# A change to a kernel

A Trainium2 kernel in Tile. Each change is traced through the code before it is run; then its result is given, and at the end why.

## The kernel

This version passes the check below. Parts that the changes do not touch are left out, as marked.

~~~python
from contextlib import ExitStack
import concourse.bass as bass
import concourse.tile as tile
from concourse import mybir
from concourse.bass import IndirectOffsetOnAxis
from concourse._compat import with_exitstack
F32 = mybir.dt.float32
I32 = mybir.dt.int32
AF = mybir.ActivationFunctionType
OP = mybir.AluOpType
AX = mybir.AxisListType
PSUM = bass.MemoryType.PSUM
DRAM = bass.MemoryType.DRAM
P = 128
EPS = 1e-5
# ... lines 16 to 20 left out
def general_path(ctx: ExitStack, tc: tile.TileContext, a: dict, out: bass.AP):
    nc = tc.nc
    N, D = a["x"].shape
    T = -(-N // P)
# ... lines 25 to 40 left out
    H, X = a["L0_ffn_att_src"].shape
# ... lines 42 to 45 left out
    PD = a["L1_gnn_Wp_T"].shape[1]
    NX = a["L1_ffn_eW1"].shape[0]
    S2 = a["L1_ffn_sW2"].shape[1]
    EH2 = a["L1_ffn_eW2"].shape[2]
    assert PD == P and S2 == P and a["L1_ffn_eW1"].shape[2] == P and X == 4 and NX == 4
    V, SC, TE, GP, SY = nc.vector, nc.scalar, nc.tensor, nc.gpsimd, nc.sync
# ... lines 52 to 56 left out
    V.tensor_scalar(ident, jp, 0.0, None, op0=OP.is_equal)
    before = const.tile([P, P], F32, name="before")
    V.tensor_scalar(before, jp, 0.0, None, op0=OP.is_lt)
# ... lines 60 to 63 left out
    def bcast_row(pool, name, ap):
        n = ap.shape[0]
        t = pool.tile([P, n], F32, name=name)
        SY.dma_start(t, bass.AP(tensor=ap.tensor, offset=ap.offset, ap=[[0, P], [1, n]]))
        return t
# ... lines 69 to 73 left out
    x_all = const.tile([P, T, D], F32, name="x_all")
    b_all = const.tile([P, T, D], F32, name="b_all")
# ... lines 76 to 85 left out
        for ps, tt, rows in node_parts(a["x"], b * TB, (b + 1) * TB):
            SY.dma_start(x_all[ps, tt, :], rows)
    y_dram = dram.tile([NP, D], F32, name="y_dram")
    hp_dram = dram.tile([NP, PD], F32, name="hp_dram")
# ... lines 90 to 104 left out
    def layer_norm(pool, t0, n):
        mv = pool.tile([P, n, 2], F32, name="ln_mv")
        for i in range(n):
            st = pool.tile([P, 6], F32, name="ln_st")
            V.bn_stats(st, x_all[:, t0 + i, :])
            V.bn_aggr(mv[:, i, :], st)
        rs = pool.tile([P, n], F32, name="ln_rs")
        V.tensor_scalar(rs, mv[:, :, 1], EPS, None, op0=OP.add)
        SC.activation(rs, rs, AF.Sqrt)
        V.reciprocal(rs, rs)
        xn = pool.tile([P, n, D], F32, name="ln_x")
        for i in range(n):
            V.tensor_scalar(
                xn[:, i, :], x_all[:, t0 + i, :], mv[:, i, 0:1], rs[:, i : i + 1],
                op0=OP.subtract, op1=OP.mult,
            )
        return xn
    def transposed(psum, dst, src, n=2):
        pt = psum.tile([P, n, P], F32, name="pt")
        for c in range(n):
            TE.transpose(pt[:, c, :], src[:, c * P : (c + 1) * P], ident)
        SC.activation(dst, pt.rearrange("p c k -> p (c k)"), AF.Copy)
# ... lines 127 to 133 left out
        V.tensor_scalar(g, f, 0.0, float(N), op0=OP.is_lt, op1=OP.mult)
# ... lines 135 to 142 left out
        V.tensor_scalar(neg, f, 0.0, None, op0=OP.is_lt)
# ... lines 144 to 163 left out
    def gather(dst, table, idx):
        GP.indirect_dma_start(
            out=dst, out_offset=None, in_=table[0:NP, :],
            in_offset=IndirectOffsetOnAxis(ap=idx, axis=0),
        )
    def scatter(table, idx, src, add=True):
# ... lines 170 to 181 left out
    src1 = edges.tile([P, T1], I32, name="src1")
    row1 = edges.tile([P, T1], I32, name="row1")
    ew = edges.tile([P, T1], F32, name="ew")
    load_edges(ew, a["edge_weight"], 0.0)
    with tc.tile_pool(name="ix", bufs=1) as ix:
# ... lines 187 to 191 left out
        dst1, bad1, away1 = destinations(edges, ix, raw_d, T1)
    groups1 = [(g, min(G, T1 - g)) for g in range(0, T1, G)]
    with (
        tc.tile_pool(name="w0", bufs=1) as wp,
        tc.tile_pool(name="n0", bufs=2) as wk,
        tc.tile_pool(name="pt0", bufs=3, space=PSUM) as pst,
        tc.tile_pool(name="p0", bufs=3, space=PSUM) as psm,
# ... lines 199 to 212 left out
                pm = psm.tile([P, 2, D], F32, name="pm")
# ... lines 214 to 218 left out
        tc.tile_pool(name="w1", bufs=1) as wp,
        tc.tile_pool(name="e1", bufs=2) as wk,
        tc.tile_pool(name="pr1", bufs=1, space=PSUM) as psr,
        tc.tile_pool(name="pt1", bufs=2, space=PSUM) as pst,
        tc.tile_pool(name="p1", bufs=2, space=PSUM) as psm,
# ... lines 224 to 249 left out
            eq = wk.tile([P, G, P], F32, name="eq")
# ... lines 251 to 262 left out
                ph = psm.tile([P, 2, D], F32, name="ph")
# ... lines 264 to 280 left out
    gate = att.tile([P, T, X], F32, name="gate")
    with tc.tile_pool(name="gat", bufs=1) as gat:
        rows0 = gat.tile([P, T, RW], F32, name="rows0")
        gtab = gat.tile([P, T, HX + 2 * H], F32, name="gtab")
        with (
            tc.tile_pool(name="w2", bufs=1) as wp,
            tc.tile_pool(name="n2", bufs=2) as wk,
            tc.tile_pool(name="pt2", bufs=2, space=PSUM) as pst,
# ... lines 289 to 314 left out
                    gt = wk.tile([P, D], F32, name="gt")
                    transposed(pst, gt, parts[0][:, i, 0:D])
                    pm = psm.tile([P, D], F32, name="pm")
# ... lines 318 to 324 left out
                pg = psm.tile([P, TB, HX], F32, name="pg")
# ... lines 326 to 356 left out
        tc.tile_pool(name="i3", bufs=1) as ip,
        tc.tile_pool(name="e3", bufs=2) as wk,
        tc.tile_pool(name="pr3", bufs=1, space=PSUM) as psr,
        tc.tile_pool(name="pe3", bufs=2, space=PSUM) as pse,
        tc.tile_pool(name="p3", bufs=2, space=PSUM) as psm,
    ):
        src2 = ip.tile([P, C2], I32, name="src2")
        at2 = ip.tile([P, C2], I32, name="at2")
        with tc.tile_pool(name="ix3", bufs=1) as ix:
# ... lines 366 to 373 left out
        GW = HX + 2 * H
# ... lines 375 to 388 left out
            eq = wk.tile([P, G, P], F32, name="eq")
# ... lines 390 to 393 left out
            off = wk.tile([P, G, P], F32, name="off")
# ... lines 395 to 432 left out
            pm = psm.tile([P, G, HX + H], F32, name="pm")
# ... lines 434 to 438 left out
    def route(pool, s, g):
        c = {}
        for j in range(4):
            for k in range(j + 1, 4):
                c[j, k] = pool.tile([P, T], F32, name=f"c{j}{k}")
                V.tensor_tensor(c[j, k], s[:, :, j], s[:, :, k], op=OP.is_ge)
        rank = pool.tile([P, T, 4], F32, name="rank")
        for k in range(4):
            V.memset(rank[:, :, k], float(3 - k))
            for j in range(4):
                if j < k:
                    V.tensor_add(rank[:, :, k], rank[:, :, k], c[j, k])
                elif j > k:
                    V.tensor_sub(rank[:, :, k], rank[:, :, k], c[k, j])
        sel = [pool.tile([P, T, 4], F32, name=f"sel{i}") for i in range(2)]
        top = [pool.tile([P, T], F32, name=f"top{i}") for i in range(2)]
        pick = pool.tile([P, T, 4], F32, name="pick")
        for i in range(2):
            V.tensor_scalar(sel[i], rank, float(i), None, op0=OP.is_equal)
            V.tensor_mul(pick, sel[i], s)
            V.tensor_reduce(top[i], pick, axis=AX.X, op=OP.add)
        V.tensor_sub(top[1], top[1], top[0])
        SC.activation(top[1], top[1], AF.Exp)
        V.tensor_scalar(top[0], top[1], 1.0, None, op0=OP.add)
        V.reciprocal(top[0], top[0])
        V.tensor_mul(top[1], top[1], top[0])
        for i in range(2):
            V.tensor_mul(sel[i], sel[i], top[i].unsqueeze(2).to_broadcast([P, T, 4]))
        V.tensor_add(g, sel[0], sel[1])
    with tc.tile_pool(name="n4", bufs=1) as wk:
# ... lines 469 to 506 left out
        V.tensor_reduce(mu, ag, axis=AX.X, op=OP.add)
# ... lines 508 to 511 left out
        V.tensor_reduce(mu, sq, axis=AX.X, op=OP.add)
# ... lines 513 to 518 left out
        score = wk.tile([P, T, X], F32, name="score")
# ... lines 520 to 522 left out
    BT = 4
    blocks = [(t, min(BT, T - t)) for t in range(0, T, BT)]
    def moving(t0, n, c):
        return b_all[:, t0 : t0 + n, c * P : (c + 1) * P]
    with (
        tc.tile_pool(name="w5", bufs=1) as wp,
        tc.tile_pool(name="n5", bufs=2) as wk,
        tc.tile_pool(name="ph5", bufs=3, space=PSUM) as psh,
        tc.tile_pool(name="py5", bufs=3, space=PSUM) as psy,
# ... lines 532 to 538 left out
        for t0, n in blocks:
# ... lines 540 to 542 left out
                    ph = psh.tile([P, BT, P], F32, name="ph")
# ... lines 544 to 552 left out
                    py = psy.tile([P, D], F32, name="py")
                    mm(py, lambda f: hh[:, f, i, :], lambda f: w2[e][:, f, :], NF)
                    yo = wk.tile([P, D], F32, name="yo")
# ... lines 556 to 561 left out
    with (
        tc.tile_pool(name="w6", bufs=1) as wp,
        tc.tile_pool(name="n6", bufs=2) as wk,
        tc.tile_pool(name="pt6", bufs=2, space=PSUM) as pst,
        tc.tile_pool(name="p6", bufs=2, space=PSUM) as psm,
# ... lines 567 to 582 left out
                pm = psm.tile([P, PD], F32, name="pm")
# ... lines 584 to 597 left out
        tc.tile_pool(name="e7", bufs=2) as wk,
        tc.tile_pool(name="pr7", bufs=2, space=PSUM) as psr,
        tc.tile_pool(name="p7", bufs=2, space=PSUM) as psm,
# ... lines 601 to 603 left out
            hg = wk.tile([P, G, PD], F32, name="hg", bufs=3)
# ... lines 605 to 613 left out
            eq = wk.tile([P, G, P], F32, name="eq")
# ... lines 615 to 632 left out
    with (
        tc.tile_pool(name="w8", bufs=1) as wp,
        tc.tile_pool(name="n8", bufs=2) as wk,
        tc.tile_pool(name="pt8", bufs=2, space=PSUM) as pst,
        tc.tile_pool(name="p8", bufs=2, space=PSUM) as psm,
# ... lines 638 to 641 left out
        gb = bcast_row(wp, "gb", a["L1_ffn_gb"])
        lg = wp.tile([P, T, NX], F32, name="lg")
# ... lines 644 to 656 left out
                gt = wk.tile([P, PD], F32, name="gt")
                transposed(pst, gt, parts[0][:, i, :], 1)
                pm = psm.tile([P, D], F32, name="pm")
# ... lines 660 to 662 left out
            pg = psm.tile([P, TB, NX], F32, name="pg")
# ... lines 664 to 672 left out
        V.tensor_reduce(m, lg, axis=AX.X, op=OP.max)
        V.tensor_sub(lg, lg, m.unsqueeze(2).to_broadcast([P, T, NX]))
        SC.activation(lg, lg, AF.Exp)
        V.tensor_reduce(m, lg, axis=AX.X, op=OP.add)
# ... lines 677 to 679 left out
    with (
        tc.tile_pool(name="w9", bufs=1) as wp,
        tc.tile_pool(name="n9", bufs=2) as wk,
        tc.tile_pool(name="ph9", bufs=3, space=PSUM) as psh,
        tc.tile_pool(name="py9", bufs=3, space=PSUM) as psy,
    ):
# ... lines 686 to 691 left out
        ew3 = wp.tile([EH2, NX, D], F32, name="ew3")
# ... lines 693 to 696 left out
        eb2 = wp.tile([EH2, NX], F32, name="eb2")
# ... lines 698 to 702 left out
        sb3 = bcast_row(wp, "sb3", a["L1_ffn_sb3"])
        eb3 = [bcast_row(wp, f"eb3_{e}", a["L1_ffn_eb3"][e]) for e in range(NX)]
        for t0, n in blocks:
            h1 = wk.tile([P, 2, BT, P], F32, name="h1")
            for f in range(2):
                ph = psh.tile([P, BT, P], F32, name="ph")
# ... lines 709 to 714 left out
            ph = psh.tile([P, BT, P], F32, name="ph")
            mm(ph[:, :n, :], lambda c: sw2[:, c, :], lambda c: h1[:, c, :n, :])
            SC.activation(h2[:, :n, :], ph[:, :n, :], AF.Relu, bias=sb2)
            g2 = wk.tile([EH2, NX, BT, P], F32, name="g2")
            for e in range(NX):
                g1 = wk.tile([P, BT, P], F32, name="g1")
                ph = psh.tile([P, BT, P], F32, name="ph")
                mm(ph[:, :n, :], lambda c: ew1[e][:, c, :], lambda c: moving(t0, n, c))
                SC.activation(g1[:, :n, :], ph[:, :n, :], AF.Relu, bias=eb1[:, e : e + 1])
                ph = psh.tile([P, BT, P], F32, name="ph")
# ... lines 725 to 728 left out
            for i in range(n):
                t = t0 + i
                py = psy.tile([P, D], F32, name="py")
                mm(py, lambda c: h2[:, i, :], lambda c: sw3[:, c, :], 1)
                yo = wk.tile([P, D], F32, name="yo")
                V.tensor_add(yo, py, sb3)
                V.tensor_add(x_all[:, t, :], x_all[:, t, :], yo)
                for e in range(NX):
                    py = psy.tile([P, D], F32, name="py")
                    mm(py, lambda c: g2[:, e, i, :], lambda c: ew3[:, e, :], 1)
                    yo = wk.tile([P, D], F32, name="yo")
# ... lines 740 to 748 left out
def kernel_body(ctx: ExitStack, tc: tile.TileContext, a: dict, out: bass.AP):
    nc = tc.nc
    N, D = a["x"].shape
    T = -(-N // P)
    NP = T * P
# ... lines 754 to 756 left out
    NB = T // TB
# ... lines 758 to 764 left out
    CW = 18
    WE = CW * P
    G = 8
    G1 = 6
    H, X = a["L0_ffn_att_src"].shape
    HX = H * X
    GW = HX + 2 * H
    HV = HX + H
    F = a["L0_ffn_W1"].shape[2]
    NF = F // P
    PD = a["L1_gnn_Wp_T"].shape[1]
    NX = a["L1_ffn_eW1"].shape[0]
    S2 = a["L1_ffn_sW2"].shape[1]
    EH2 = a["L1_ffn_eW2"].shape[2]
# ... lines 779 to 783 left out
    V, SC, TE, GP, SY = nc.vector, nc.scalar, nc.tensor, nc.gpsimd, nc.sync
# ... lines 785 to 789 left out
    with ExitStack() as fast:
        const = fast.enter_context(tc.tile_pool(name="const", bufs=1))
        dram = fast.enter_context(tc.tile_pool(name="dram", bufs=1, space=DRAM))
# ... lines 793 to 795 left out
        V.tensor_scalar(ident, jp, 0.0, None, op0=OP.is_equal)
# ... lines 797 to 800 left out
        lane = const.tile([P, P], F32, name="lane")
# ... lines 802 to 808 left out
        def bcast_row(pool, name, ap):
            n = ap.shape[0]
            t = pool.tile([P, n], F32, name=name)
            SY.dma_start(t, bass.AP(tensor=ap.tensor, offset=ap.offset, ap=[[0, P], [1, n]]))
            return t
# ... lines 814 to 818 left out
        edges = fast.enter_context(tc.tile_pool(name="edges", bufs=1))
        src1 = edges.tile([P, T, CW], I32, name="src1")
        dst1 = edges.tile([P, T, CW], F32, name="dst1")
# ... lines 822 to 861 left out
            tot = pool.tile([P, D], F32, name="pt")
# ... lines 863 to 875 left out
        x_all = const.tile([P, T, D], F32, name="x_all")
        b_all = const.tile([P, T, D], F32, name="b_all")
# ... lines 878 to 891 left out
        hp_dram = dram.tile([NP, PD], F32, name="hp_dram")
        gat_dram = dram.tile([NP, HX + 2 * H], F32, name="gat_dram")
        WS = D + 1
# ... lines 895 to 898 left out
        def norm_scale(pool, t0, n):
            mv = pool.tile([P, n, 2], F32, name="ln_mv")
            for i in range(n):
                st = pool.tile([P, 6], F32, name="ln_st")
                V.bn_stats(st, x_all[:, t0 + i, :])
                V.bn_aggr(mv[:, i, :], st)
            rs = pool.tile([P, n], F32, name="ln_rs")
# ... lines 906 to 909 left out
        def layer_norm(pool, t0, n):
            mv, rs = norm_scale(pool, t0, n)
            xn = pool.tile([P, n, D], F32, name="ln_x")
            for i in range(n):
                V.tensor_scalar(
                    xn[:, i, :], x_all[:, t0 + i, :], mv[:, i, 0:1], rs[:, i : i + 1],
                    op0=OP.subtract, op1=OP.mult,
                )
            return xn
        def transposed(psum, dst, src, n=2):
            pt = psum.tile([P, n, P], F32, name="pt")
            for c in range(n):
                TE.transpose(pt[:, c, :], src[:, c * P : (c + 1) * P], ident)
            SC.activation(dst, pt.rearrange("p c k -> p (c k)"), AF.Copy)
# ... lines 924 to 934 left out
        def gather(dst, table, idx):
            GP.indirect_dma_start(
                out=dst, out_offset=None, in_=table[0:NP, :],
                in_offset=IndirectOffsetOnAxis(ap=idx, axis=0),
            )
# ... lines 940 to 964 left out
        def equal(pool, w, g):
            eq = pool.tile([P, G1, P], F32, name="eq")
            V.tensor_tensor(
                eq, lane[:, None, :].to_broadcast([P, G1, P]),
                dst1[:, w, g * G1 : (g + 1) * G1].unsqueeze(2).to_broadcast([P, G1, P]),
                op=OP.is_equal,
            )
            return eq
        att = fast.enter_context(tc.tile_pool(name="att", bufs=1))
        gate = att.tile([P, T, X], F32, name="gate")
# ... lines 975 to 980 left out
        def make_keys(ix, k):
# ... lines 982 to 989 left out
            last = ix.tile([P, n], F32, name="last")
# ... lines 991 to 1013 left out
        def sorted_edges(pst, wk):
# ... lines 1015 to 1023 left out
            for c in range(KA // P):
                pt = pst.tile([P, 4, P], F32, name="pt")
# ... lines 1026 to 1042 left out
        with ExitStack() as layer:
# ... lines 1044 to 1068 left out
            with (
                tc.tile_pool(name="w0", bufs=1) as w0,
                tc.tile_pool(name="n0", bufs=3) as wk,
                tc.tile_pool(name="ix2", bufs=1) as ix,
                tc.tile_pool(name="pt0", bufs=3, space=PSUM) as pst,
                tc.tile_pool(name="p0", bufs=3, space=PSUM) as psm,
                tc.tile_pool(name="pq0", bufs=1, space=PSUM) as psq,
            ):
# ... lines 1077 to 1084 left out
                for b in range(NB):
                    mv, rs = norm_scale(wk, b * TB, TB)
                    off = wk.tile([P, TB], F32, name="off")
# ... lines 1088 to 1090 left out
                    for i in range(TB):
                        t = b * TB + i
                        xn = wk.tile([P, D], F32, name="xn")
                        SC.activation(
                            xn, x_all[:, t, :], AF.Identity, bias=off[:, i : i + 1],
                            scale=rs[:, i : i + 1],
# ... lines 1097 to 1099 left out
                        pm = psm.tile([P, 2, D], F32, name="pm")
# ... lines 1101 to 1111 left out
            with (
                tc.tile_pool(name="e1", bufs=2) as wk,
                tc.tile_pool(name="pt1", bufs=2, space=PSUM) as pst,
                tc.tile_pool(name="ph1", bufs=2, space=PSUM) as psh,
                tc.tile_pool(name="pe1", bufs=2, space=PSUM) as pse,
                tc.tile_pool(name="p1", bufs=2, space=PSUM) as psm,
            ):
                sources, equals, et, hs, sums = {}, {}, {}, {}, {}
# ... lines 1120 to 1144 left out
                def hidden(k):
                    q, j = pairs[k]
                    ph = psh.tile([P, 2, D], F32, name="ph")
# ... lines 1148 to 1157 left out
                def add_up(k):
                    q, j = pairs[k]
                    w, g = groups1[q]
                    if k % NPW == 0:
                        sums[w] = pse.tile([P, WS], F32, name="pe")
                    h = hbuf[k % len(hbuf)]
                    for i in range(2):
                        t = g * G1 + j + i
                        TE.matmul(
                            sums[w], equals[q][:, j + i, :], h[:, i, :],
                            start=t == 0, stop=t == CW - 1,
                        )
                def end_of(w):
# ... lines 1171 to 1178 left out
                    gt = wk.tile([P, D], F32, name="gt")
                    transposed(psm, gt, ag)
                    yield
                    pm = psm.tile([P, D], F32, name="pt")
# ... lines 1183 to 1188 left out
                    xn = layer_norm(wk, w, 1)
# ... lines 1190 to 1193 left out
                    pg = psm.tile([P, D], F32, name="pt")
# ... lines 1195 to 1250 left out
        sums = attention.enter_context(tc.tile_pool(name="sums", bufs=1))
# ... lines 1252 to 1255 left out
        weights = fast.enter_context(tc.tile_pool(name="ew", bufs=1, side="right"))
        ew = weights.tile([P, T, CW], F32, name="ew")
# ... lines 1258 to 1260 left out
        psh = experts.enter_context(tc.tile_pool(name="ph5", bufs=2, space=PSUM))
        psy = experts.enter_context(tc.tile_pool(name="py5", bufs=2, space=PSUM))
# ... lines 1263 to 1265 left out
        def experts1():
# ... lines 1267 to 1278 left out
            def first(u, f):
# ... lines 1280 to 1282 left out
                ph = psh.tile([P, 2, P], F32, name="ph")
# ... lines 1284 to 1290 left out
            def second(u, i):
                e, t0, n = units[u]
                if i == 0:
                    sent[u] = n5.tile([P, 2, D], F32, name="ys")
                py = psy.tile([P, D], F32, name="py")
                mm(py, lambda f: hidden[u][:, f, i, :], lambda f: weights[e][1][:, f, :], NF)
                V.tensor_add(sent[u][:, i, :], py, weights[e][2])
                if i == n - 1:
                    SY.dma_start(
                        y1_nodes[:, t0 : t0 + n, e * D : (e + 1) * D], sent.pop(u)[:, :n, :]
                    )
                    hidden.pop(u)
# ... lines 1303 to 1317 left out
        def advance(queue, n):
            for _ in range(n):
                if queue and next(queue[0], queue) is queue:
                    queue.pop(0)
        layers = [experts1()]
        part = sums.tile([P, 3, T, H], BF16, name="part")
        with (
            tc.tile_pool(name="n2", bufs=1) as n2,
# ... lines 1326 to 1328 left out
            tc.tile_pool(name="px3", bufs=1, space=PSUM) as psx,
        ):
# ... lines 1331 to 1336 left out
            px = psx.tile([P, P + 2 * G * HV], F32, name="px")
            lanes = px[:, 0:P]
# ... lines 1339 to 1348 left out
            def fetch(g):
                got[g] = wk.tile([P, G, GW], F32, name="sg", bufs=6)
                for j in range(G):
                    gather(got[g][:, j, :], gat_dram, src2[:, g * G + j : g * G + j + 1])
            def score(g, half):
# ... lines 1354 to 1390 left out
            def spread_out(g):
                at = P + g % 2 * G * HV
# ... lines 1393 to 1410 left out
            def add_up(g):
                b0 = first_block(g)
                po = pso.tile([P, NK, HV], F32, name="po")
                B, pp = Bs.pop(g), pps.pop(g)
                for j in range(G):
                    TE.matmul(
                        po.rearrange("p b v -> p (b v)"), B[:, j, :],
                        pp[:, j, :, :].rearrange("p b v -> p (b v)"),
                        start=j == 0, stop=j == G - 1,
                    )
                V.tensor_add(acc[:, b0 : b0 + NK, :], acc[:, b0 : b0 + NK, :], po)
            def count_last(k):
# ... lines 1423 to 1428 left out
                V.tensor_tensor(
                    q, lane64[:, None, :].to_broadcast([P, G, T]),
                    high[:, k : k + G].unsqueeze(2).to_broadcast([P, G, T]), op=OP.is_equal,
                )
                pc = psy.tile([P, D], F32, name="py")
                for j in range(G):
                    TE.matmul(pc[:, 0:T], b[:, j, :], q[:, j, :], start=j == 0, stop=j == G - 1)
                V.tensor_add(count, count, pc[:, 0:T])
            last_columns = list(range(KB, KT, G))
            for k in range(NA + 5):
                if k < NA:
                    fetch(k)
                stages = [
                    (k - 2, lambda g: score(g, 0)), (k - 2, lambda g: score(g, 1)),
                    (k - 3, weigh), (k - 4, spread_out), (k - 4, one_hot), (k - 5, add_up),
                ]
                for g, stage in stages:
                    if 0 <= g < NA:
                        stage(g)
                    advance(layers, 1)
                if k % 2 and last_columns:
                    count_last(last_columns.pop(0))
                for w in range(k * T // (NA + 5), (k + 1) * T // (NA + 5)):
                    SY.dma_start(ew[:, w, :], window_rows(a["edge_weight"], start_of(w)))
            while last_columns:
                count_last(last_columns.pop(0))
                advance(layers, 1)
        def route(pool, s, g, n=T):
            c = {}
            for j in range(4):
                for k in range(j + 1, 4):
                    c[j, k] = pool.tile([P, n], F32, name=f"c{j}{k}")
                    V.tensor_tensor(c[j, k], s[:, :, j], s[:, :, k], op=OP.is_ge)
            rank = pool.tile([P, n, 4], F32, name="rank")
            for k in range(4):
                V.memset(rank[:, :, k], float(3 - k))
                for j in range(4):
                    if j < k:
                        V.tensor_add(rank[:, :, k], rank[:, :, k], c[j, k])
                    elif j > k:
                        V.tensor_sub(rank[:, :, k], rank[:, :, k], c[k, j])
            sel = [pool.tile([P, n, 4], F32, name=f"sel{i}") for i in range(2)]
            top = [pool.tile([P, n], F32, name=f"top{i}") for i in range(2)]
            pick = pool.tile([P, n, 4], F32, name="pick")
            for i in range(2):
                V.tensor_scalar(sel[i], rank, float(i), None, op0=OP.is_equal)
                V.tensor_mul(pick, sel[i], s)
                V.tensor_reduce(top[i], pick, axis=AX.X, op=OP.add)
            V.tensor_sub(top[1], top[1], top[0])
            SC.activation(top[1], top[1], AF.Exp)
            V.tensor_scalar(top[0], top[1], 1.0, None, op0=OP.add)
            V.reciprocal(top[0], top[0])
            V.tensor_mul(top[1], top[1], top[0])
            for i in range(2):
                V.tensor_mul(sel[i], sel[i], top[i].unsqueeze(2).to_broadcast([P, n, 4]))
            V.tensor_add(g, sel[0], sel[1])
        fetched = attention.enter_context(tc.tile_pool(name="y1", bufs=6))
        def gates(n2, wk, psa):
            V.tensor_reduce(good2[:, 2:3], count, axis=AX.X, op=OP.add)
            one = n2.tile([P, 1], F32, name="one")
            V.tensor_scalar(one, pid, float(LAST - 1), None, op0=OP.is_equal)
            pick = n2.tile([P, P], F32, name="pick")
            V.tensor_scalar(pick, ones, one, None, op0=OP.mult)
            pl = psa.tile([P, GW], F32, name="pl")
            TE.matmul(pl, pick, gtab[:, T - 1, :], start=True, stop=True)
            last = n2.tile([P, GW], F32, name="last")
            V.tensor_copy(last, pl)
# ... lines 1496 to 1498 left out
            of_last = (
                last[:, None, HV:].to_broadcast([P, T, H]),
                last[:, None, 0:HV].to_broadcast([P, T, HV]),
            )
            for z, (score, _) in zip(z2, (own, of_last)):
                V.tensor_tensor(z, a_dst, score, op=OP.add)
                V.scalar_tensor_tensor(z, z, 0.2, z, op0=OP.mult, op1=OP.max)
                SC.activation(z, z, AF.Exp)
            yield
            big = n2.tile([P, 2], F32, name="big")
            sq = n2.tile([P, T, H], F32, name="sqh")
            for i, v in enumerate((a_dst, gtab[:, :, HV:])):
                V.tensor_tensor(sq, v, v, op=OP.mult)
                V.tensor_reduce(big[:, i : i + 1], sq, axis=AX.XY, op=OP.max)
            V.tensor_scalar(big, big, 900.0, None, op0=OP.is_gt)
            V.tensor_reduce(good2[:, 4:5], big, axis=AX.X, op=OP.add)
            yield
            V.tensor_mul(z2[1], z2[1], count.unsqueeze(2).to_broadcast([P, T, H]))
            for z, (_, values) in zip(z2, (own, of_last)):
                for x in range(X + 1):
                    at = slice(x * H, (x + 1) * H)
                    V.tensor_tensor(val[:, :, at], values[:, :, at], z, op=OP.mult)
                    if x % 2:
                        yield
                V.tensor_add(acc, acc, val)
                yield
            bg = bcast_row(wk, "bg", a["L0_ffn_b_gat_T"])
            gamma = bcast_row(wk, "gamma", a["L0_ffn_ln_gamma_T"])
            beta = bcast_row(wk, "beta", a["L0_ffn_ln_beta_T"])
            ag = wk.tile([P, T, HX], F32, name="ag")
            V.tensor_scalar(acc[:, :, HX:], acc[:, :, HX:], 1e-16, None, op0=OP.add)
            V.reciprocal(acc[:, :, HX:], acc[:, :, HX:])
            yield
            for x in range(X):
                at = slice(x * H, (x + 1) * H)
                V.tensor_mul(ag[:, :, at], acc[:, :, at], acc[:, :, HX:])
                if x % 2:
                    yield
# ... lines 1537 to 1540 left out
            V.tensor_reduce(mu, ag, axis=AX.X, op=OP.add)
            yield
            V.tensor_scalar(mu, mu, 1.0 / HX, None, op0=OP.mult)
            V.tensor_sub(ag, ag, mu.unsqueeze(2).to_broadcast([P, T, HX]))
            yield
            sq = wk.tile([P, T, HX], F32, name="sq")
            V.tensor_mul(sq, ag, ag)
            V.tensor_reduce(mu, sq, axis=AX.X, op=OP.add)
            V.tensor_scalar(mu, mu, 1.0 / HX, EPS, op0=OP.mult, op1=OP.add)
            SC.activation(mu, mu, AF.Sqrt)
            yield
            V.reciprocal(mu, mu)
            V.tensor_mul(ag, ag, mu.unsqueeze(2).to_broadcast([P, T, HX]))
            yield
            V.tensor_mul(ag, ag, wide(gamma))
            V.tensor_add(ag, ag, wide(beta))
            yield
            score = wk.tile([P, T, X], F32, name="score")
            V.tensor_reduce(score, ag.rearrange("p t (x h) -> p t x h", h=H), axis=AX.X, op=OP.add)
            V.tensor_scalar(score, score, 1.0 / H, None, op0=OP.mult)
            yield
            route(wk, score, gate)
# ... lines 1563 to 1565 left out
        ):
            work = [gates(wk, wk, psa)]
            while work:
                advance(work, 1)
                advance(layers, 3)
            while layers:
                advance(layers, 1)
        experts.close()
        BT = 4
        blocks = [(t, min(BT, T - t)) for t in range(0, T, BT)]
        wp = fast.enter_context(tc.tile_pool(name="w8", bufs=1, side="right"))
        w2t = wp.tile([P, D], F32, name="w2t")
        gw = wp.tile([P, 2, NX], F32, name="gw")
        with (
            tc.tile_pool(name="w6", bufs=1) as w6,
            tc.tile_pool(name="n6", bufs=2) as wk,
            tc.tile_pool(name="pt6", bufs=2, space=PSUM) as pst,
            tc.tile_pool(name="ph6", bufs=2, space=PSUM) as psh,
            tc.tile_pool(name="pq6", bufs=2, space=PSUM) as psq,
            tc.tile_pool(name="po6", bufs=2, space=PSUM) as pso,
        ):
            wpt = load_rows(w6, "wpt", a["L1_gnn_Wp_T"])
            bp = w6.tile([P, 1], F32, name="bp")
            with nc.allow_non_contiguous_dma(reason="a bias, one element a partition"):
# ... lines 1590 to 1592 left out
            b1 = bcast_row(w6, "b1", a["L1_gnn_b1"])
            b2 = bcast_row(w6, "b2", a["L1_gnn_b2"])
            V.tensor_add(b1, b1, b2)
            hp_nodes = nodes(hp_dram)
            ys, norm, xns, xts, hts, hps = {}, {}, {}, {}, {}, {}
            def load_outputs(w):
                ys[w] = fetched.tile([P, X, D], F32, name="y1")
                SY.dma_start(ys[w].rearrange("p e d -> p (e d)"), y1_nodes[:, w, :])
            def combine(w):
                y = ys.pop(w)
                for e in range(X):
                    V.scalar_tensor_tensor(
                        x_all[:, w, :], y[:, e, :], gate[:, w, e : e + 1], x_all[:, w, :],
                        op0=OP.mult, op1=OP.add,
                    )
                st = wk.tile([P, 6], F32, name="ln_st")
                V.bn_stats(st, x_all[:, w, :])
                mv = wk.tile([P, 2], F32, name="ln_mv", bufs=3)
                V.bn_aggr(mv, st)
                rs = wk.tile([P, 1], F32, name="ln_rs", bufs=3)
                V.tensor_scalar(rs, mv[:, 1:2], EPS, None, op0=OP.add)
                SC.activation(rs, rs, AF.Sqrt)
                norm[w] = mv, rs
            def normed(w):
                mv, rs = norm.pop(w)
                V.reciprocal(rs, rs)
                off = wk.tile([P, 1], F32, name="off")
                V.scalar_tensor_tensor(off, mv[:, 0:1], -1.0, rs, op0=OP.mult, op1=OP.mult)
                xns[w] = wk.tile([P, D], F32, name="xn", bufs=3)
                SC.activation(xns[w], x_all[:, w, :], AF.Identity, bias=off, scale=rs)
                V.tensor_add(x_all[:, w, :], x_all[:, w, :], b1)
            def turn(w):
                xts[w] = wk.tile([P, D], F32, name="xt", bufs=3)
                transposed(pst, xts[w], xns.pop(w))
            def project(w):
                xt = xts.pop(w)
                ph = psh.tile([P, P], F32, name="ph")
                mm(ph, lambda c: wpt[:, c, :], lambda c: xt[:, c * P : (c + 1) * P])
                hts[w] = wk.tile([P, P], F32, name="ht", bufs=3)
                SC.activation(hts[w], ph, AF.Relu, bias=bp)
            def send(w):
                ht = hts.pop(w)
                if w % TB == 0:
                    hps[w // TB] = wk.tile([P, TB, PD], F32, name="hp")
                hp = hps[w // TB]
                pq = psq.tile([P, P], F32, name="pq")
                TE.transpose(pq, ht, ident)
                SC.activation(hp[:, w % TB, :], pq, AF.Square)
                po = pso.tile([P, D], F32, name="po")
                mm(po, lambda c: ht, lambda c: w1t, 1)
                V.tensor_add(x_all[:, w, :], x_all[:, w, :], po)
                if w % TB == TB - 1:
                    SY.dma_start(hp_nodes[:, w - TB + 1 : w + 1, :], hps.pop(w // TB))
            for w in range(6):
                load_outputs(w)
            for k in range(T + 4):
                for w, stage in (
                    (k, combine), (k - 1, normed), (k - 2, turn), (k - 3, project), (k - 4, send)
                ):
                    if 0 <= w < T:
                        stage(w)
                if k + 6 < T:
                    load_outputs(k + 6)
                if k == 8:
                    SY.dma_start(w2t, a["L1_gnn_W2_T"])
                    SY.dma_start(gw, a["L1_ffn_gW"].rearrange("(c p) n -> p c n", p=P))
# ... lines 1659 to 1680 stand in the diff
            eb2 = wp.tile([EH2, NX], F32, name="eb2")
            with nc.allow_non_contiguous_dma(reason="a bias, one element a partition"):
                SY.dma_start(sb1, a["L1_ffn_sb1"].rearrange("(c p) -> p c", p=P))
# ... lines 1684 to 1716 stand in the diff
                    mm(
                        ph[:, :n, :], lambda c: sw1[:, c, f * P : (f + 1) * P],
                        lambda c: moving(t0, n, c),
# ... lines 1720 to 1736 stand in the diff
                h2 = wk.tile([P, BT, P], F32, name="h2")
                ph = psh.tile([P, BT, P], F32, name="ph")
                mm(ph[:, :n, :], lambda c: sw2[:, c, :], lambda c: h1[:, c, :n, :])
                SC.activation(h2[:, :n, :], ph[:, :n, :], AF.Relu, bias=sb2)
                yield
                for e in range(NX):
# ... lines 1743 to 1815 stand in the diff
        ):
            pg = psm.tile([P, NB + 6], F32, name="pg")
            TE.matmul(pg[:, 0 : NB + 1], ones, good[:, 0 : NB + 1], start=True, stop=True)
            TE.matmul(pg[:, NB + 1 :], ones, good2, start=True, stop=True)
            n = wk.tile([P, NB + 6], F32, name="n")
            V.tensor_copy(n, pg)
            miss = wk.tile([P, 3], F32, name="miss")
            V.tensor_reduce(miss[:, 0:1], n[:, 0:NB], axis=AX.X, op=OP.add)
            V.tensor_tensor(miss[:, 0:1], miss[:, 0:1], n[:, NB : NB + 1], op=OP.not_equal)
            for i in range(2):
                k = NB + 1 + 2 * i
                V.tensor_tensor(
                    miss[:, i + 1 : i + 2], n[:, k : k + 1], n[:, k + 1 : k + 2], op=OP.not_equal
                )
            some = wk.tile([P, 1], F32, name="some")
            V.tensor_reduce(some, miss, axis=AX.X, op=OP.add)
            V.tensor_add(some, some, n[:, NB + 5 : NB + 6])
            V.tensor_scalar(redo, some, 0.5, None, op0=OP.is_gt)
    again = nc.values_load(
        redo[0:1, 0:1], min_val=0, max_val=1,
        skip_runtime_bounds_check_because="a comparison's result",
    )
    with tc.If(again > 0):
        general_path(tc, a, out)
_UNUSED = {"L0_gnn_u"}
_TRANSPOSED = {"L1_gnn_Wp", "L1_gnn_W1", "L1_gnn_W2"}
_BY_EXPERT = {"L0_ffn_b_gat", "L0_ffn_ln_gamma", "L0_ffn_ln_beta"}
# ... lines 1843 to 1870 left out
~~~

## The check

Each version is built for the chip and then run in the instruction-level simulator with its race detector on. The run must end, and the outputs must be finite and agree with the reference within bounds. A version can fail by a data race, a semaphore race, a deadlock, NaN or inf, wrong values, a read of memory that it has not written, or a refusal by the build. The simulator fills memory that was never written with NaN and refuses most reads of bytes that still belong to an earlier tile. Tile gives a tile its slot at its first write; tiles of one tag take their slots in the order in which the code first writes them, while other ready work may be reordered; a deadlock over slots is found when the kernel is built.

## Change 1, to the kernel above

~~~diff
--- before.py
+++ after.py
@@ -1659,22 +1659,19 @@
         attention.close()
         with (
             tc.tile_pool(name="e7", bufs=2) as wk,
-            tc.tile_pool(name="n9", bufs=1) as wg2,
             tc.tile_pool(name="pe7", bufs=2, space=PSUM) as pse,
             tc.tile_pool(name="p7", bufs=1, space=PSUM) as psm,
             tc.tile_pool(name="ph9", bufs=2, space=PSUM) as psh,
             tc.tile_pool(name="py9", bufs=2, space=PSUM) as psy,
+            tc.tile_pool(name="px9", bufs=1, space=PSUM) as psx,
         ):
             gb = bcast_row(wp, "gb", a["L1_ffn_gb"])
-            lg = wp.tile([P, T, NX], F32, name="lg")
             sw1 = load_rows(wp, "sw1", a["L1_ffn_sW1"])
             sw2 = load_rows(wp, "sw2", a["L1_ffn_sW2"])
             sw3 = load_rows(wp, "sw3", a["L1_ffn_sW3"])
             ew1 = [load_rows(wp, f"ew1_{e}", a["L1_ffn_eW1"][e]) for e in range(NX)]
             ew2 = wp.tile([P, NX, EH2], F32, name="ew2")
             SY.dma_start(ew2, a["L1_ffn_eW2"].rearrange("e p n -> p e n"))
-            ew3 = wp.tile([EH2, NX, D], F32, name="ew3")
-            SY.dma_start(ew3, a["L1_ffn_eW3"].rearrange("e p n -> p e n"))
             sb1 = wp.tile([P, 2], F32, name="sb1")
             sb2 = wp.tile([P, 1], F32, name="sb2")
             eb1 = wp.tile([P, NX], F32, name="eb1")
@@ -1684,33 +1681,117 @@
                 SY.dma_start(sb2, a["L1_ffn_sb2"].rearrange("(c p) -> p c", p=P))
                 SY.dma_start(eb1, a["L1_ffn_eb1"].rearrange("e p -> p e"))
                 SY.dma_start(eb2, a["L1_ffn_eb2"].rearrange("e p -> p e"))
-            sb3 = bcast_row(wp, "sb3", a["L1_ffn_sb3"])
-            eb3 = [bcast_row(wp, f"eb3_{e}", a["L1_ffn_eb3"][e]) for e in range(NX)]
+            ew3 = wp.tile([EH2 + 1, NX, D], F32, name="ew3")
+            SY.dma_start(ew3[0:EH2, :, :], a["L1_ffn_eW3"].rearrange("e p n -> p e n"))
+            last = slice(EH2, EH2 + 1)
+            SY.dma_start(ew3[last, :, :], a["L1_ffn_eb3"].rearrange("(o e) n -> o e n", o=1))
+            sb3 = wp.tile([EH2 + 1, D], F32, name="sb3")
+            SY.dma_start(sb3[last, :], a["L1_ffn_sb3"].rearrange("(o n) -> o n", o=1))
+            V.tensor_add(
+                ew3[last, :, :], ew3[last, :, :],
+                sb3[last, None, :].to_broadcast([1, NX, D]),
+            )
+            g2s = [wp.tile([EH2 + 1, NX, BT, P], F32, name=f"g2_{i}") for i in range(2)]
+            for g2 in g2s:
+                V.memset(g2[last, :, :, :], 1.0)
+            NQ = BT * NX
+            px = psx.tile([P, P + 8 * NQ], F32, name="px")
+            lanes = px[:, 0:P]
+            V.tensor_copy(lanes, lane)
+            lower = wp.tile([P, NX, NX], F32, name="lower")
+            V.memset(lower, 0.0)
+            for k in range(1, NX):
+                V.memset(lower[:, k, 0:k], 1.0)
+            place = wp.tile([P, NX], F32, name="place")
+            for k in range(NX):
+                V.memset(place[:, k : k + 1], float(NX - 1 - k))
+            second = wp.tile([P, 2], F32, name="second")
+            V.memset(second[:, 0:1], 0.0)
+            V.memset(second[:, 1:2], 1.0)
+            def area(at, n):
+                return px[:, P + at : P + at + n]
+            logits = {}
             def end_of2(w, pe):
                 gt = wk.tile([P, P], F32, name="gt")
                 SC.activation(gt, pe, AF.Sqrt)
                 yield
-                pm = psm.tile([P, D], F32, name="pm")
+                pm = psm.tile([P, D], F32, name="pt")
                 mm(pm, lambda c: gt, lambda c: w2t, 1)
                 V.tensor_add(x_all[:, w, :], x_all[:, w, :], pm)
-                xn = layer_norm(wk, w, 1)
+                st = wk.tile([P, 6], F32, name="ln_st")
+                V.bn_stats(st, x_all[:, w, :])
+                mv = wk.tile([P, 2], F32, name="ln_mv")
+                V.bn_aggr(mv, st)
+                rs = wk.tile([P, 1], F32, name="ln_rs")
+                V.tensor_scalar(rs, mv[:, 1:2], EPS, None, op0=OP.add)
+                SC.activation(rs, rs, AF.Sqrt)
                 yield
-                transposed(psm, b_all[:, w, :], xn[:, 0, :])
+                V.reciprocal(rs, rs)
+                off = wk.tile([P, 1], F32, name="off")
+                V.tensor_scalar(off, mv[:, 0:1], rs, -1.0, op0=OP.mult, op1=OP.mult)
+                xn = wk.tile([P, D], F32, name="xn")
+                SC.activation(xn, x_all[:, w, :], AF.Identity, bias=off, scale=rs)
                 yield
-                pg = psm.tile([P, D], F32, name="pm")
+                transposed(psm, b_all[:, w, :], xn)
+                yield
+                pg = psm.tile([P, D], F32, name="pt")
                 mm(pg[:, 0:NX], lambda c: b_all[:, w, c * P : (c + 1) * P], lambda c: gw[:, c, :])
-                V.tensor_add(lg[:, w, :], pg[:, 0:NX], gb)
+                i = w % BT
+                V.tensor_add(area(w // BT % 2 * NQ + i * NX, NX), pg[:, 0:NX], gb)
+            def gates2(t0, n):
+                q = n * NX
+                s = area(t0 // BT % 2 * NQ, q).rearrange("p (n k) -> p n k", k=NX)
+                m = wk.tile([P, BT], F32, name="m")[:, :n]
+                V.tensor_reduce(m, s, axis=AX.X, op=OP.max)
+                V.tensor_sub(s, s, m.unsqueeze(2).to_broadcast([P, n, NX]))
+                SC.activation(s, s, AF.Exp)
+                yield
+                V.tensor_reduce(m, s, axis=AX.X, op=OP.add)
+                V.reciprocal(m, m)
+                score = wk.tile([P, BT, NX], F32, name="score")[:, :n, :]
+                V.tensor_mul(score, s, m.unsqueeze(2).to_broadcast([P, n, NX]))
+                V.tensor_copy(s, score)
+                ge = area(2 * NQ, q * NX).rearrange("p (n k j) -> p n k j", k=NX, j=NX)
+                V.tensor_tensor(
+                    ge, s.unsqueeze(2).to_broadcast([P, n, NX, NX]),
+                    score.unsqueeze(3).to_broadcast([P, n, NX, NX]), op=OP.is_ge,
+                )
+                yield
+                low_ge = wk.tile([P, BT, NX, NX], F32, name="low_ge")[:, :n, :, :]
+                V.tensor_mul(
+                    low_ge.rearrange("p n k j -> p n (k j)"),
+                    ge.rearrange("p n k j -> p n (k j)"),
+                    lower.rearrange("p k j -> p (k j)")[:, None, :].to_broadcast([P, n, NX * NX]),
+                )
+                V.tensor_copy(ge, low_ge)
+                V.tensor_sub(ge, ge, low_ge.rearrange("p n k j -> p n j k"))
+                rank = area(6 * NQ, q).rearrange("p (n k) -> p n k", k=NX)
+                V.tensor_reduce(rank, ge, axis=AX.X, op=OP.add)
+                V.tensor_add(rank, rank, place[:, None, :].to_broadcast([P, n, NX]))
+                yield
+                sel = area(2 * NQ, 2 * q).rearrange("p (n i k) -> p n i k", i=2, k=NX)
+                V.tensor_tensor(
+                    sel, rank.unsqueeze(2).to_broadcast([P, n, 2, NX]),
+                    second[:, None, :, None].to_broadcast([P, n, 2, NX]), op=OP.is_equal,
+                )
+                pick = area(4 * NQ, 2 * q).rearrange("p (n i k) -> p n i k", i=2, k=NX)
+                V.tensor_mul(pick, sel, score.unsqueeze(2).to_broadcast([P, n, 2, NX]))
+                V.tensor_reduce(m, pick[:, :, 0, :], axis=AX.X, op=OP.add)
+                less = area(7 * NQ, n)
+                V.tensor_reduce(less, pick[:, :, 1, :], axis=AX.X, op=OP.add)
+                V.tensor_sub(less, less, m)
+                SC.activation(less, less, AF.Exp)
+                yield
+                share = wk.tile([P, BT, 2], F32, name="share")[:, :n, :]
+                V.tensor_scalar(share[:, :, 0], less, 1.0, None, op0=OP.add)
+                V.reciprocal(share[:, :, 0], share[:, :, 0])
+                V.tensor_mul(share[:, :, 1], less, share[:, :, 0])
+                V.tensor_mul(pick, sel, share.unsqueeze(3).to_broadcast([P, n, 2, NX]))
+                V.tensor_reduce(
+                    gate[:, t0 : t0 + n, :], pick.rearrange("p n i k -> p n k i"),
+                    axis=AX.X, op=OP.add,
+                )
             def experts2(t0, n):
-                tt = slice(t0, t0 + n)
-                s = lg[:, tt, :]
-                m = wg2.tile([P, BT], F32, name="m")
-                V.tensor_reduce(m[:, :n], s, axis=AX.X, op=OP.max)
-                V.tensor_sub(s, s, m[:, :n].unsqueeze(2).to_broadcast([P, n, NX]))
-                SC.activation(s, s, AF.Exp)
-                V.tensor_reduce(m[:, :n], s, axis=AX.X, op=OP.add)
-                V.reciprocal(m[:, :n], m[:, :n])
-                V.tensor_mul(s, s, m[:, :n].unsqueeze(2).to_broadcast([P, n, NX]))
-                route(wg2, s, gate[:, tt, :], n)
                 h1 = wk.tile([P, 2, BT, P], F32, name="h1")
                 for f in range(2):
                     ph = psh.tile([P, BT, P], F32, name="ph")
@@ -1720,17 +1801,17 @@
                     )
                     SC.activation(h1[:, f, :n, :], ph[:, :n, :], AF.Relu, bias=sb1[:, f : f + 1])
                     yield
-                g1, g2 = {}, wk.tile([EH2, NX, BT, P], F32, name="g2")
+                g1, g2 = {}, g2s[t0 // BT % 2]
                 def first(e):
                     g1[e] = wk.tile([P, BT, P], F32, name="g1")
                     ph = psh.tile([P, BT, P], F32, name="ph")
                     mm(ph[:, :n, :], lambda c: ew1[e][:, c, :], lambda c: moving(t0, n, c))
                     SC.activation(g1[e][:, :n, :], ph[:, :n, :], AF.Relu, bias=eb1[:, e : e + 1])
-                def second(e):
+                def then(e):
                     ph = psh.tile([P, BT, P], F32, name="ph")
                     mm(ph[:EH2, :n, :], lambda c: ew2[:, e, :], lambda c: g1[e][:, :n, :], 1)
                     SC.activation(
-                        g2[:, e, :n, :], ph[:EH2, :n, :], AF.Relu, bias=eb2[:, e : e + 1]
+                        g2[0:EH2, e, :n, :], ph[:EH2, :n, :], AF.Relu, bias=eb2[:, e : e + 1]
                     )
                 first(0)
                 yield
@@ -1743,73 +1824,78 @@
                     if e + 1 < NX:
                         first(e + 1)
                         yield
-                    second(e)
+                    then(e)
                     yield
                 for i in range(n):
                     t = t0 + i
                     py = psy.tile([P, D], F32, name="py")
                     mm(py, lambda c: h2[:, i, :], lambda c: sw3[:, c, :], 1)
-                    yo = wk.tile([P, D], F32, name="yo")
-                    V.tensor_add(yo, py, sb3)
-                    V.tensor_add(x_all[:, t, :], x_all[:, t, :], yo)
+                    V.tensor_add(x_all[:, t, :], x_all[:, t, :], py)
                     for e in range(NX):
                         py = psy.tile([P, D], F32, name="py")
                         mm(py, lambda c: g2[:, e, i, :], lambda c: ew3[:, e, :], 1)
-                        yo = wk.tile([P, D], F32, name="yo")
-                        V.tensor_add(yo, py, eb3[e])
                         V.scalar_tensor_tensor(
-                            x_all[:, t, :], yo, gate[:, t, e : e + 1], x_all[:, t, :],
+                            x_all[:, t, :], py, gate[:, t, e : e + 1], x_all[:, t, :],
                             op0=OP.mult, op1=OP.add,
                         )
                         if e % 2:
                             yield
                 for ps, tt, rows in node_parts(out, t0, t0 + n):
                     SY.dma_start(rows, x_all[ps, tt, :])
-            ends, layers = [], []
-            fetched = {}
-            def fetch(w, g):
-                hg = wk.tile([P, G1, PD], F32, name="hg", bufs=8)
+            NG2 = CW // G1
+            order2 = [(w, g) for w in range(T) for g in range(NG2)]
+            gathered, equals = {}, {}
+            def fetch(k):
+                w, g = order2[k]
+                gathered[k] = wk.tile([P, G1, PD], F32, name="hg", bufs=11)
                 for j in range(G1):
                     t = g * G1 + j
-                    gather(hg[:, j, :], hp_dram, src1[:, w, t : t + 1])
-                fetched[w, g] = hg
-            order2 = [(w, g) for w in range(T) for g in range(CW // G1)]
-            for k in range(6):
-                fetch(*order2[k])
-            done = 0
-            for k, (w, g) in enumerate(order2):
-                if k + 6 < len(order2):
-                    fetch(*order2[k + 6])
-                if g == 0:
-                    pe = pse.tile([P, P], F32, name="pe")
-                hg = fetched.pop((w, g))
-                eq = equal(wk, w, g)
+                    gather(gathered[k][:, j, :], hp_dram, src1[:, w, t : t + 1])
+            def weights_of(k):
+                w, g = order2[k]
+                equals[k] = wk.tile([P, G1, P], F32, name="eq", bufs=3)
                 for j in range(G1):
                     t = g * G1 + j
-                    SC.activation(
-                        hg[:, j, :], hg[:, j, :], AF.Copy, scale=ew[:, w, t : t + 1]
-                    )
+                    V.tensor_scalar(
+                        equals[k][:, j, :], lanes, dst1[:, w, t : t + 1], ew[:, w, t : t + 1],
+                        op0=OP.is_equal, op1=OP.mult,
+                    )
+            def add_up(k):
+                w, g = order2[k]
+                if g == 0:
+                    sums[w] = pse.tile([P, P], F32, name="pe")
+                hg, eq = gathered.pop(k), equals.pop(k)
                 for j in range(G1):
                     t = g * G1 + j
-                    TE.matmul(pe, hg[:, j, :], eq[:, j, :], start=t == 0, stop=t == CW - 1)
-                if ends:
-                    left = len(ends)
-                    advance(ends, 2)
-                    if len(ends) < left:
+                    TE.matmul(sums[w], hg[:, j, :], eq[:, j, :], start=t == 0, stop=t == CW - 1)
+            sums, ends, routes, layers = {}, [], [], []
+            AHEAD = 9
+            for k in range(AHEAD):
+                fetch(k)
+            weights_of(0)
+            k, w, done = 0, 0, 0
+            while k < len(order2) or ends or routes or layers:
+                if k + AHEAD < len(order2):
+                    fetch(k + AHEAD)
+                if k + 1 < len(order2):
+                    weights_of(k + 1)
+                if k < len(order2):
+                    add_up(k)
+                    if k % NG2 == NG2 - 1:
+                        ends.append(end_of2(k // NG2, sums.pop(k // NG2)))
+                advance(layers, 1)
+                for end in list(ends):
+                    if next(end, ends) is ends:
+                        ends.remove(end)
+                        w += 1
                         t0, n = blocks[done]
-                        if w - 1 == t0 + n - 1:
+                        if w == t0 + n:
+                            routes.append(gates2(t0, n))
                             layers.append(experts2(t0, n))
                             done += 1
-                if g == CW // G1 - 1:
-                    ends.append(end_of2(w, pe))
-                advance(layers, 2)
-            while ends:
-                advance(ends, 1)
-            while done < len(blocks):
-                layers.append(experts2(*blocks[done]))
-                done += 1
-            while layers:
+                advance(routes, 1)
                 advance(layers, 1)
+                k += 1
         with (
             tc.tile_pool(name="chk", bufs=1) as wk,
             tc.tile_pool(name="pchk", bufs=1, space=PSUM) as psm,
~~~

### Trace

1. The hunks, in diff order.
   - Pools: `n9` goes. `psx` arrives with bufs=1.
   - Weights: `lg` goes. `ew3` and `sb3` become `EH2 + 1` rows high, `eb3` goes, and `g2s`, `px`, `lower`, `place`, `second` are added in `wp`/`psx`.
   - `end_of2`: the norm is split over more yields, tag `pm` becomes `pt`, and logits go into `px`.
   - `gates2`: new, works in regions of `px`, writes `gate`.
   - `experts2`: routing removed, `second` renamed `then`, `g2` alternates, biases come through the matmul.
   - Main loop: `hg` bufs 8 to 11, `eq` bufs=3 with the edge weight folded in, new queue `routes` beside `ends` and `layers`.

2. PSUM banks. D is 256, since `transposed` takes two blocks of P. `pe` 2 banks, `pt` 1 (1 KiB for [P, D] and for [P, 2, P]), `ph` 2 at 4·128·4 = 2048 B, `py` 2. `px` has 128 + 8·16 = 256 floats, 1 KiB, so 1 bank. The sum is 8, exactly the limit. The old form was 2 + 2 (`pm`, `pt`) + 2 + 2, also 8; renaming `pm` to `pt` frees the bank that `px` takes. `experts` and `attention` are closed above.

3. SBUF. `hg` grows by 3·3072 B and `eq` by 3072 B. `g2` moves at equal size (16 KiB either way). `yo` loses 2 KiB, `eb3` 4 KiB, and `lg` and `n9` go. Net growth is about 6 KiB or less. T is not printed, so no total can be formed; nothing printed shows an overflow.

4. One `pt` slot with two `ends` in flight: can a tile be held across a yield while another wants the slot? `pm` is written by `mm` and read by `V.tensor_add(x_all...)` before the next yield; `transposed` writes and copies out in one step; `pg` is read at once by `V.tensor_add(area(...), pg[:, 0:NX], gb)`. No tile crosses a yield, so it closes.

5. The extra row. `ew3[0:EH2]` is filled by one DMA, row `last` by `eb3` as [1, NX, D]; `sb3[last, :]` by another. The add reads only `last` rows, both starting at partition EH2, so in the same quadrant. The memset fills row `last` of `g2` for all BT. `then` writes `g2[0:EH2, e, :n, :]`, and the matmul reads all EH2 + 1 rows for i < n: every byte is written. Rows of `sb3` below `last` are never read. EH2 is not printed; the tiles of `EH2 + 1` rows imply it is below 128, and a start partition must suit the engine. A multiple of 32 such as 64 does.

6. Is the arithmetic the same? Each expert yields y_e + eb3_e + sb3, scaled by gate_e. The two shares are 1/(1+x) and x/(1+x), which sum to 1, so `sb3` is added once. It agrees.

7. `px` regions, NQ = 16: logits 0–31 (two halves by block parity), `ge` 32–95, `rank` 96–111, `less` 112–115, `sel` 32–63, `pick` 64–95. `sel` overwrites `ge` after `rank` is reduced. The last index is 115 of 128. Inside the bounds.

8. A Vector instruction may take only one tensor input from PSUM; the Trainium skill's PSUM page says the second reads as zeros. Each line:
   - `tensor_sub(s, s, m)`, `tensor_mul(score, s, m)`: `m` in SBUF.
   - `ge`: `s` PSUM against `score` SBUF.
   - `low_ge`: `ge` against `lower`, SBUF.
   - `tensor_sub(ge, ge, low_ge...)`: `low_ge` SBUF.
   - `rank + place`, `rank` against `second`: second operand SBUF.
   - `sel * score`, `less - m`, `less * share`, `sel * share`: one PSUM each.
   - `scalar_tensor_tensor(x_all, py, gate, x_all)`: one PSUM.
   
   All outputs in PSUM are F32. GpSimd touches none of it.

9. Rank. `ge[k, j]` = s_j ≥ s_k. With `lower` 1 for j < k, `low_ge[k, j]` equals the old `c[j, k]`. After the copy and subtraction, row k sums to Σ_{j<k} c[j,k] − Σ_{j>k} c[k,j], and `place` adds 3 − k. That is `route`'s rank. `second` holds 0 and 1, so `sel` picks ranks 0 and 1; `less` is top1 − top0. The final reduction over i of "p n k i" gives `gate[:, t0:t0+n, :]`. The patterns need three free dimensions at most, which fits the three 3-D patterns that the skill names for this layout.

10. Bank sharing: ScalarE runs Exp in place in `px` while VectorE reads `lanes` from the same bank. Could that collide? Tile orders any two engines on one bank of a tensor, so the accesses are serialised.

11. Main loop, NG2 = 3. Trip 0: `fetch(9)`, `weights_of(1)`, `add_up(0)`. Live `hg` tiles are k..k+9, ten of eleven slots. `eq` has two live of three. Trip 2: window 0 ends, and `end_of2` step 1 runs that trip, reading `pe`. Its five steps take trips 2–6; window 1 starts at trip 5. Two overlap, in order; `gt`, `ln_mv`, `ln_rs`, `xn` with two slots each last one step, so no slot cycle. `pe` with two slots is read in the trip where it closes.

12. Window 3 closes at trip 11 and finishes at trip 15: w = 4, `routes` and `layers` get block 0. `gates2` runs trips 15–19 and writes `gate` at 19. `experts2` advances once at 15, twice at 16, 17 and 18, then once before the routes at 19: 8 advances. Its yields before the first `gate` read are two for `h1`, one after `first(0)`, one after `h2`, then 7 in the expert loop, so the read falls in advance 12. The writer precedes it in program order, so the dependency is the right one.

13. Steady state: a block takes 12 trips and `experts2` needs about 20 advances of 24 offered; the queue stays short, and a late start only moves the read of `gate` later. The logits half of block b is rewritten by block b+2, long after. The last trips: the `while` runs until every list is empty; `blocks[done]` is read only when an `end` finishes, so at most T times and within range.

14. Names. `second` is now a tile and the function is `then`; `last` is a slice, while `gates` and `make_keys` bind their own. `sums`, `equals`, `fetch`, `add_up`, `layers` are rebound after earlier users have drained. `logits` is unused. Closures are called after `sums, ends, ...` is bound.

15. `V.tensor_scalar(equals..., lanes, dst1, ew, ...)`: data from PSUM, two F32 per-partition scalars. Previously `hg` was scaled by `ew` and `eq` was unscaled; the product is equal. `V.tensor_scalar(off, mv, rs, -1.0, ...)` pairs a pointer scalar with an immediate, which the skill's scalar operands allow.

16. Weighing. No fault is found. The riskiest new access is the `px` work in PSUM, closed by one PSUM operand per instruction and by `tensor_copy(s, score)` with `score` kept in SBUF. What remains open is the unprinted SBUF total and EH2. The forecast is a pass.

Verdict before the run: it passes the check (chance of passing: 82 in 100).

### Result

The version passed the check. It also gave the right result on a Trainium2 chip.

## Why change 1 passed

A near version deadlocked:

~~~text
DeadlockException: Deadlock detected!
Tile gt_30465 (needed by I-30466, InstActivation from kernel.py::1716) is waiting for a slot of tag 'gt' (without tag= or offset=, a tile's tag is its name) of pool 'e7' (bufs=2); all of that tag's slots are held by gt_30125, gt_30289.
Tile pe_29951 (needed by I-29952, InstMatmult from kernel.py::1870) is waiting for a slot of tag 'pe' (without tag= or offset=, a tile's tag is its name) of pool 'pe7' (bufs=2); all of that tag's slots are held by pe_29698, pe_29815.
[cut]
~~~

From that version to this one:

~~~diff
--- before.py
+++ after.py
@@ -1885,13 +1885,13 @@
                         ends.append(end_of2(k // NG2, sums.pop(k // NG2)))
                 advance(layers, 1)
-                left = len(ends)
-                advance(ends, 2 if k % NG2 == 0 else 1)
-                if len(ends) < left:
-                    w += 1
-                    t0, n = blocks[done]
-                    if w == t0 + n:
-                        routes.append(gates2(t0, n))
-                        layers.append(experts2(t0, n))
-                        done += 1
+                for end in list(ends):
+                    if next(end, ends) is ends:
+                        ends.remove(end)
+                        w += 1
+                        t0, n = blocks[done]
+                        if w == t0 + n:
+                            routes.append(gates2(t0, n))
+                            layers.append(experts2(t0, n))
+                            done += 1
                 advance(routes, 1)
                 advance(layers, 1)
~~~

The easiest place to break was the drain of `end_of2`. It has four yields, so it needs five `next` calls, and its first segment, `SC.activation(gt, pe, AF.Sqrt)`, is what frees `pe`. Tag `pe` has two slots, and a window closes every three trips (`NG2` = 3).

The line that holds is `for end in list(ends):` with `next(end, ends)`: every open window moves once a trip. Window w reads its `pe` in trip 3w+2, the trip that closes it, and ends at 3w+6; `pe` of window w+2 is first written at 3w+6. At most two windows are open.

The near version used `advance(ends, 2 if k % NG2 == 0 else 1)`, which moves only the head of the queue: 2+1+1 = 4 calls per window against 5 needed. Counted by hand (not run), window 5's first segment is call 26. Only 25 calls have been made when trip 21 writes window 7's `pe`, so that read comes after it in the code.

In the message, `pe_29951` waits on `pe_29698` and `pe_29815`, and `gt_30465` waits on two `gt` tiles. Likely `gt_30465` is the read that would free `pe_29698`; the message does not name that pair. The slot rule comes from the message, the counts from the code.

The trace in hindsight. The forecast was right. Step 11 decided it: five steps over trips 2–6, two windows overlapping, and `pe` read in the trip where it closes. It did not weigh a head-only drain, which at four calls per window falls one short of the five needed.

Recounted and standing: eight PSUM banks, `px` regions up to index 115, ten of eleven `hg` slots, eight advances by trip 19 against eleven yields before the `gate` read, and 20 calls of `experts2` in 24.

Steps 3 and 5 rested on values not printed: T for the SBUF total, and a guess that EH2 is "such as 64". The result settles that the build accepts both the space and the start partition. The chip run separately supports the values.

To carry over. When a kernel drains generator stages from a queue, compare the calls made per produced item with the calls one item needs. Then check that the segment freeing a slot is written before the code first writes the tile that reuses it, or is ready work that can be reordered ahead of that write.
